# A change to a kernel

A Trainium2 kernel in raw Bass for eight cores. Each change is traced through the code before it is run; then its result is given, and at the end why.

## The inputs

From the reference program:

~~~python
kernel_name = 'mk_macaron_d2_jaxref_r8_1ef8f4'
~~~

The reference program's inputs, by name, type and shape, before any split over the cores:

~~~text
L0_attn_x: float32 [16, 512, 128]
L0_attn_in_proj_w: float32 [384, 128]
L0_attn_in_proj_b: float32 [384]
L0_attn_out_proj_w: float32 [128, 128]
L0_attn_out_proj_b: float32 [128]
L0_ffn_Wq: float32 [128, 128]
L0_ffn_Wk: float32 [128, 128]
L0_ffn_Wv: float32 [128, 128]
L0_ffn_Wo: float32 [128, 128]
L0_ffn_Wff: float32 [128, 128]
L1_attn_ln1_w: float32 [128]
L1_attn_ln1_b: float32 [128]
L1_attn_wq: float32 [128, 128]
L1_attn_bq: float32 [128]
L1_attn_wk: float32 [128, 128]
L1_attn_bk: float32 [128]
L1_attn_wv: float32 [128, 128]
L1_attn_bv: float32 [128]
L1_attn_wo: float32 [128, 128]
L1_attn_bo: float32 [128]
L1_attn_ln2_w: float32 [128]
L1_attn_ln2_b: float32 [128]
L1_attn_fc_w: float32 [128, 512]
L1_attn_fc_b: float32 [512]
L1_attn_proj_w: float32 [512, 128]
L1_attn_proj_b: float32 [128]
L1_ffn_w_gate: float32 [352, 128]
L1_ffn_w_up: float32 [352, 128]
L1_ffn_w_down: float32 [128, 352]
~~~

## The kernel

This version passes the check below. Parts that the changes do not touch are left out, as marked.

~~~python
from contextlib import ExitStack
import numpy as np
import concourse.bass as bass
from concourse import mybir
from concourse.alu_op_type import AluOpType as ALU
ACT = mybir.ActivationFunctionType
AX = mybir.AxisListType
F32 = mybir.dt.float32
BF16 = mybir.dt.bfloat16
U32 = mybir.dt.uint32
CORES = 8
P = 128
BATCHES, SEQ, D = 16, 512, 128
NB = BATCHES // CORES
NT = SEQ // P
H, DH = 16, 8
HG = 4
NG = H // HG
EW = DH + 1
VW = 32
PARTS = 3
# ... lines 22 to 25 left out
EPS_DEN = 1e-6
# ... lines 27 to 32 left out
MLP = 512
FF = 352
# ... lines 35 to 102 left out
STAGE1_PE = """
# ... lines 104 to 123 left out
    f_av:2.6 f_xT:3 f_av:2.7 f_scores:2.38 f_q:3 f_k:3 f_scores:2.39 f_v:3 f_scores:2.40-45 f_av:2.8-9
    f_scores:2.46-54 f_av:2.10 f_scores:2.55-56 f_av:2.11 f_scores:2.57-62 f_av:2.12 f_scores:2.63 f_av:2.13
    f_scores:3.0-6 f_av:2.14 f_scores:3.7-8 f_av:2.15 f_scores:3.9-12 wo:2 f_scores:3.13-14 f_av:3.0 zT:2
    f_scores:3.15-17 f_av:3.1 ff:2 f_scores:3.18-20 f_av:3.2-3 f_scores:3.21-30 f_av:3.4-5 f_scores:3.31-38 f_av:3.6
# ... lines 128 to 176 stand in the diff
        name, at = text.split(":")
        n, _, indices = at.partition(".")
        first, _, last = indices.partition("-")
# ... lines 180 to 183 left out
    for step in steps(STAGE1_PE):
        if step[0] in RING_STEPS:
            banks[step] = len(banks) % RING
    return banks
def macaron(nc,
# ... lines 189 to 193 left out
    with ExitStack() as ctx:
        x = ctx.enter_context(nc.sbuf_tensor("x", [P, NB * NT * D], F32))
        ident = ctx.enter_context(nc.sbuf_tensor("ident", [P, P], F32))
        neg_half = ctx.enter_context(nc.sbuf_tensor("neg_half", [P, NT], F32))
# ... lines 198 to 200 left out
        x_loaded = [ctx.enter_context(nc.semaphore(f"x_loaded{i}")) for i in range(NB)]
        ident_done, consts = (ctx.enter_context(nc.semaphore(name)) for name in ("ident_done", "consts"))
        with nc.Block() as block:
# ... lines 204 to 209 left out
            def _(pool):
                pool.memset(ident[:, :], 0.0).then_inc(consts, 1)
# ... lines 212 to 237 left out
def attention_layers(nc, env, qx, ffn_weights, attn_weights, fp4_weights, wT, wdT, x_loaded):
    x, ident, neg_half, ident_done, consts, used = env
    wq_in, wk_in, wv_in, wo_in, wff_in = ffn_weights
    inw, inb, outw, outb = attn_weights
    with ExitStack() as ctx:
        def sb(name, shape, dt=F32):
            return ctx.enter_context(nc.sbuf_tensor(name, shape, dt))
        def sem(name):
            used.append(ctx.enter_context(nc.semaphore(name)))
            return used[-1]
# ... lines 248 to 250 left out
        def bank(step, n, i=0):
# ... lines 252 to 266 left out
        stats_done, bn_done, vare_done, rstd_done, xn_done, xT_pe, xT_done = (
            sem(name) for name in ("stats_done", "bn_done", "vare_done", "rstd_done", "xn_done", "xT_pe", "xT_done"))
        proj_pe = {w: sem(f"proj_pe_{w}") for w in "qkv"}
        part1, part2, part3, rest_done, spilled = (
            {w: sem(f"{name}_{w}") for w in "qk"} for name in ("part1", "part2", "part3", "rest_done", "spilled"))
# ... lines 272 to 282 left out
        f_loaded, f_wo_loaded, f_permuted, vs_zeroed = (
            sem(name) for name in ("f_loaded", "f_wo_loaded", "f_permuted", "vs_zeroed"))
        f_v_done, f_sc_pe, f_max_done, f_exp_done = (
            sem(f"f_{name}") for name in ("v_done", "sc_pe", "max_done", "exp_done"))
        f_inv_done, f_vs_done, f_av_pe, f_u_done = (
            sem(f"f_{name}") for name in ("inv_done", "vs_done", "av_pe", "u_done"))
        f_wo_pe, f_zT_pe, f_zT_done, f_ff_pe = (sem(f"f_{name}") for name in ("wo_pe", "zT_pe", "zT_done", "ff_pe"))
        f_z_done, f_ssq_done, f_ssq_bounded, f_rn_done = (
            [sem(f"f_{name}{i}") for i in range(2)] for name in ("z_done", "ssq_done", "ssq_bounded", "rn_done"))
        f_gelu_done, f_x_updated = sem("f_gelu_done"), sem("f_x_updated")
# ... lines 293 to 305 left out
        a_loaded, a_turned_pe, masks_done, a_wt_done, va_ones, minus_done, minus_rows = (
            sem(name) for name in ("a_loaded", "a_turned_pe", "masks_done", "a_wt_done", "va_ones",
                                   "minus_done", "minus_rows"))
        a_v_done, a_max_pe, a_max_done = sem("a_v_done"), sem("a_max_pe"), sem("a_max_done")
        padded = sem("padded")
        a_mp1, a_mp2, a_mp3, a_mp4 = (sem(f"a_{name}") for name in ("mpart1", "mrest_done", "mpart2", "mpart3"))
        a_mT_pe, a_mT_done = sem("a_mT_pe"), sem("a_mT_done")
        a_mrow = [sem(f"a_mrow{g}") for g in range(NG)]
        a_sc_pe, a_exp_done, a_causal_done, a_av_pe, a_u_done = (
            sem(f"a_{name}") for name in ("sc_pe", "exp_done", "causal_done", "av_pe", "u_done"))
        a_uT_pe, a_rden_done, a_cx_done = sem("a_uT_pe"), sem("a_rden_done"), sem("a_cx_done")
        a_cT_pe, a_cT_done, a_wo_pe = sem("a_cT_pe"), sem("a_cT_done"), sem("a_wo_pe")
        a_biased_done, a_x_updated = sem("a_biased_done"), sem("a_x_updated")
        stacked = [[sem(f"stacked{i}_{c}") for c in range(len(STACK_HEADS))] for i in range(NB)]
# ... lines 320 to 330 left out
        def _(sp):
# ... lines 332 to 345 left out
            def rows_of_minus_one():
                sp.wait_ge(minus_done, 1)
                sp.wait_ge(padded, 2 * NB)
                for t in ks:
                    sp.dma_start(t[MROW:P, :, :], minus[:, :].unsqueeze(1).broadcast_to([PARTS, H, SEQ])).then_inc(minus_rows, 16)
# ... lines 351 to 494 left out
        def _(act):
            act.wait_ge(consts, CONSTS)
            act.activation(warm[:, :], neg_half[:, :], ACT.Exp)
            def f_exps(n, r):
# ... lines 499 to 502 left out
                act.activation(pt[q % NBUF][:, j, i * SEQ:(i + 1) * SEQ], bank("f_scores", n, r), ACT.Exp,
                               bias=f_negmax[:, r % 16:r % 16 + 1],
# ... lines 505 to 545 left out
            def a_first_part(n, w):
# ... lines 547 to 550 left out
                act.activation(parts[w][:, 0, :], bank(f"a_{w}", n), ACT.Identity,
                               bias=(a_bq if w == "q" else a_bk)[:, 0:1]).then_inc(part1[w], 1)
# ... lines 553 to 613 left out
        def _(dve):
# ... lines 615 to 681 left out
                dve.tensor_copy(f_z[:, :, :], bank("wo", n).rearrange("p (t d) -> p t d", d=D)).then_inc(f_z_done[0], 1)
# ... lines 683 to 694 left out
            def q_stats():
# ... lines 696 to 807 left out
        def _(pe):
            pe.wait_ge(ident_done, 1)
            freed = {}
            def take(step, n, i, semaphore, value):
                at = banks[step, n, i]
                if at in freed:
                    pe.wait_ge(*freed[at])
                freed[at] = (semaphore, value)
                return ps_ring[:, at, :]
            def turn(dst, src, done):
                for t in range(NT):
                    last = pe.transpose(dst[:, t * P:(t + 1) * P], src(t), ident[:, :])
                last.then_inc(done, 1)
# ... lines 821 to 1008 left out
def fp4_weight_buffers(ctx, nc, used, space):
    def sb(name, shape):
        return ctx.enter_context(nc.sbuf_tensor(f"w4_{name}", shape, F32))
# ... lines 1012 to 1019 left out
def w4_load(queue, w4, w_gate, w_up, w_down):
    raw, loaded = w4["raw"], w4["loaded"]
    queue.wait_ge(w4["zeroed"], 1)
    for m, w in enumerate((w_gate, w_up)):
# ... lines 1024 to 1026 left out
        queue.dma_start(raw[0:LAST, base + (CH - 1) * D:base + CH * D], w[(CH - 1) * P:FF, :]).then_inc(loaded, 16)
    queue.dma_start(raw[:, DOWN:COLS], w_down).then_inc(loaded, 16)
def w4_quantise(dve, w4):
    raw, y, magic, amax, scale, inv, chain = (
# ... lines 1031 to 1036 left out
    dve.tensor_reduce(amax[:, :, 0], blocks(raw), AX.X, ALU.max, apply_absolute_value=True).then_inc(chain, 1)
    dve.wait_ge(chain, 1)
    dve.tensor_scalar(scale[:, :, :], amax[:, :, :], 1.0 / FP4_MAX, SCALE_MIN, ALU.mult, ALU.max).then_inc(chain, 1)
    dve.wait_ge(chain, 2)
    dve.tensor_scalar(inv[:, :, :], amax[:, :, :], TIE_DOWN / FP4_MAX, TIE_DOWN * SCALE_MIN,
                      ALU.mult, ALU.max).then_inc(chain, 1)
    dve.wait_ge(chain, 3)
    dve.reciprocal(inv[:, :, :], inv[:, :, :]).then_inc(chain, 1)
    dve.wait_ge(chain, 4)
    dve.tensor_tensor(blocks(y), blocks(raw), over(inv), ALU.mult).then_inc(chain, 1)
# ... lines 1047 to 1050 left out
    dve.tensor_scalar(magic[:, :], magic[:, :], 1.0, MAGIC, ALU.max, ALU.mult).then_inc(chain, 1)
    dve.wait_ge(chain, 7)
    dve.tensor_tensor(y[:, :], y[:, :], magic[:, :], ALU.add).then_inc(chain, 1)
    dve.wait_ge(chain, 8)
    dve.tensor_tensor(y[:, :], y[:, :], magic[:, :], ALU.subtract).then_inc(chain, 1)
    dve.wait_ge(chain, 9)
    dve.tensor_tensor(blocks(y), blocks(y), over(scale), ALU.mult).then_inc(chain, 1)
# ... lines 1058 to 1068 left out
def w4_copy(dve, w4, banks, wT, wdT):
    copied = w4["copied"]
    dve.wait_ge(w4["turned"], 3)
    for m in range(2):
        dve.tensor_copy(wT[:, m * FF:(m + 1) * FF], banks[m][:, 0:FF]).then_inc(copied, 1)
# ... lines 1074 to 1080 left out
    for name, shape in (("bnst", [P, NT, 6]), ("mv", [P, NT, 2]), ("vare", [P, NT]), ("rstd", [P, NT]),
                        ("amax", [P, XB, 1]), ("scale", [P, XB, 1]), ("over", [P, XB, 1]), ("inv", [P, XB, 1]),
                        ("T0", [P, SEQ])):
# ... lines 1084 to 1092 left out
def x_stats(dve, qx, n):
# ... lines 1094 to 1101 left out
    dve.tensor_scalar(qx["vare"][:, :], qx["mv"][:, :, 1], EPS_LN, None, ALU.add).then_inc(qx["vare_done"], 1)
# ... lines 1103 to 1107 left out
def x_normalise(dve, qx, n):
# ... lines 1109 to 1111 left out
    for t in range(NT):
        dve.tensor_scalar(qx["xn"][:, t * D:(t + 1) * D], qx["x"][:, batch_cols(n, t)], qx["mv"][:, t, 0:1],
                          qx["rstd"][:, t:t + 1], ALU.subtract, ALU.mult).then_inc(qx["xn_done"], 1)
def x_scales(dve, qx, n, i):
# ... lines 1116 to 1121 left out
    if i == 1:
        dve.wait_ge(qx["amax_done"], n + 1)
        dve.tensor_scalar(qx["over"][:, :, :], qx["amax"][:, :, :], TIE_DOWN / FP4_MAX, TIE_DOWN * SCALE_MIN,
                          ALU.mult, ALU.max).then_inc(qx["over_done"], 1)
    if i == 2:
        dve.wait_ge(qx["over_done"], n + 1)
        dve.reciprocal(qx["inv"][:, :, :], qx["over"][:, :, :]).then_inc(qx["inv_done"], 1)
def x_divide(pool, qx, n):
# ... lines 1130 to 1132 left out
    pool.tensor_scalar(qx["scale"][:, :, :], qx["amax"][:, :, :], 1.0 / FP4_MAX, SCALE_MIN,
                       ALU.mult, ALU.max).then_inc(qx["scale_done"], 1)
    pool.wait_ge(qx["inv_done"], n + 1)
    pool.tensor_tensor(x_blocks(qx["y"]), x_blocks(qx["xn"]), x_over(qx["inv"]), ALU.mult).then_inc(qx["divided"], 1)
def x_round(dve, qx, n, i):
# ... lines 1138 to 1142 left out
    if i == 1:
        dve.wait_ge(qx["exponent"], n + 1)
        dve.tensor_scalar(m[:, :], m[:, :], 1.0, MAGIC, ALU.max, ALU.mult).then_inc(qx["magic"], 1)
    if i == 2:
        dve.wait_ge(qx["magic"], n + 1)
        dve.tensor_tensor(y[:, :], y[:, :], m[:, :], ALU.add).then_inc(qx["shifted"], 1)
# ... lines 1149 to 1151 left out
def x_rescale(pool, qx, n):
# ... lines 1153 to 1156 left out
    pool.tensor_tensor(x_blocks(qx["q"]), x_blocks(qx["y"]), x_over(qx["scale"]), ALU.mult).then_inc(qx["quantised"], 1)
def fp4_and_linear_layers(nc, env, qx, wT, wdT, out, stored, l_weights):
    x, ident, neg_half, ident_done, consts, used = env
    (ln1_w, ln1_b, wq_in, bq_in, wk_in, bk_in, wv_in, bv_in, wo_in, bo_in, ln2_w, ln2_b, fc_w, fc_b, proj_w,
     proj_b) = l_weights
    with ExitStack() as ctx:
        def sb(name, shape, dt=F32):
            return ctx.enter_context(nc.sbuf_tensor(f"s2_{name}", shape, dt))
        def sem(name):
            used.append(ctx.enter_context(nc.semaphore(f"s2_{name}")))
            return used[-1]
        def ps(name):
            return ctx.enter_context(nc.psum_tensor(f"s2_{name}", [P, SEQ], F32))
# ... lines 1170 to 1175 stand in the diff
        qx["T1"] = sb("x_T1", [P, SEQ])
        silu = [sb(f"silu{i}", [P, FF]) for i in range(2)]
        h, hy, hm, hq = ([sb(f"{name}{i}", [P, FF]) for i in range(NT)] for name in ("h", "hy", "hm", "hq"))
        h_amax, h_scale, h_over, h_inv = (
            [sb(f"{name}{i}", [P, HB, 1]) for i in range(NT)] for name in ("h_amax", "h_scale", "h_over", "h_inv"))
        hqT = [sb(f"hqT{i}", [P, CH * P]) for i in range(2)]
        minus_magic_done = sem("minus_magic_done")
        h_amax_done, h_scale_done, h_over_done, h_inv_done = (
            sem(name) for name in ("h_amax_done", "h_scale_done", "h_over_done", "h_inv_done"))
        h_divided, h_exponent, h_magic, h_shifted, h_rounded, h_quantised = (
            sem(name) for name in ("h_divided", "h_exponent", "h_magic", "h_shifted", "h_rounded", "h_quantised"))
        gateup_pe, silu_done, h_done = sem("gateup_pe"), sem("silu_done"), sem("h_done")
        hT_pe, hT_done, down_pe, q_x_updated = sem("hT_pe"), sem("hT_done"), sem("down_pe"), sem("q_x_updated")
        wraw, wqkv = sb("wraw", [P, 3, D]), sb("wqkv", [P, 3, D])
        wo, wfc, wproj = sb("wo", [P, D]), sb("wfc", [P, MLP]), sb("wproj", [P, MCH, D])
# ... lines 1191 to 1193 left out
        bias, ones = sb("bias", [PARTS, BIASES * D], BF16), sb("ones", [PARTS, P], BF16)
        l_bnst = [sb(f"l_bnst{i}", [P, NT, 6]) for i in range(3)]
        l_mv = [sb(f"l_mv{i}", [P, NT, 2]) for i in range(3)]
        l_vare, l_rstd, l_shift = ([sb(f"l_{name}{i}", [P, NT]) for i in range(3)] for name in ("vare", "rstd", "shift"))
        normed = sb("normed", [P, NB * NT * D])
        z, z2 = sb("z", [P, NT * D]), sb("z2", [P, NT * D])
# ... lines 1200 to 1211 stand in the diff
            sem(name) for name in ("loaded", "cols_loaded", "permuted", "ones_done", "split_done", "bias_done"))
        l_stats_done, l_bn_done, l_vare_done, l_rstd_done, l_shift_done, applied = (
            [sem(f"l_{name}{i}") for i in range(3)]
# ... lines 1215 to 1224 stand in the diff
        def over(small, count):
            return small.broadcast_to([P, count, QB])
        def blocks(t):
            return t[:, :].rearrange("p (b q) -> p b q", q=QB)
        def multiply1(eng, n, t):
# ... lines 1230 to 1246 stand in the diff
            for i, w in enumerate((wq_in, wk_in, wv_in)):
                sp.dma_start(wraw[:, i, :], w).then_inc(loaded, 16)
            with nc.allow_non_contiguous_dma(reason="a bias by dim, then head"):
# ... lines 1250 to 1259 left out
            sp.dma_start(wo[:, :], wo_in).then_inc(cols_loaded, 16)
# ... lines 1261 to 1263 left out
            for i in range(BIASES):
                sp.dma_start(bias[:, i * D:(i + 1) * D], bparts[i:i + 1, :, :]).then_inc(bias_done, 16)
            for i in range(NB):
                sp.wait_ge(q_x_updated, NB + i + 1)
                sp.dma_start(out[i].rearrange("(t p) d -> p t d", p=P),
                             x[:, cols(i, 0, NT)].rearrange("p (t d) -> p t d", d=D)).then_inc(stored, 16)
            sp.wait_ge(stored, 16 * NB)
        @block.gpsimd
# ... lines 1272 to 1279 stand in the diff
                if n >= 1:
                    pool.wait_ge(h_quantised, j + 1 - NT)
                pool.tensor_scalar(h_scale[t][:, :, :], h_amax[t][:, :, :], 1.0 / FP4_MAX, SCALE_MIN,
                                   ALU.mult, ALU.max).then_inc(h_scale_done, 1)
                pool.wait_ge(h_inv_done, j + 1)
                pool.tensor_tensor(blocks(hy[t]), blocks(h[t]), over(h_inv[t][:, :, :], HB),
                                   ALU.mult).then_inc(h_divided, 1)
            def scale_h(n, t):
# ... lines 1288 to 1292 left out
                pool.tensor_tensor(blocks(hq[t]), blocks(hy[t]), over(h_scale[t][:, :, :], HB),
                                   ALU.mult).then_inc(h_quantised, 1)
# ... lines 1295 to 1297 left out
                    pool.wait_ge(applied[i], NT * n)
                pool.tensor_tensor(l_rstd[i][:, :], l_vare[i][:, :], neg_half[:, :], ALU.pow).then_inc(l_rstd_done[i], 1)
            def features(n, t):
# ... lines 1301 to 1320 stand in the diff
                    pool.wait_ge(l_x_updated, n)
                pool.tensor_tensor(x_plus[:, :], x[:, cols(n, 0, NT)], x1[n][:, :], ALU.add).then_inc(x_plus_done, 1)
            pool.wait_ge(consts, CONSTS)
            for step, n, t in steps(STAGE2_POOL):
                if step == "q_scale":
                    x_rstd(pool, qx, n)
                if step == "divide_x":
                    x_divide(pool, qx, n)
                if step == "scale_x":
                    x_rescale(pool, qx, n)
                if step == "divide_h":
                    divide_h(n, t)
                if step == "scale_h":
                    scale_h(n, t)
                if step == "l_scale":
                    l_ln_scale(n, t)
                if step == "features":
                    features(n, t)
                if step == "mult1":
# ... lines 1340 to 1349 stand in the diff
        def _(act):
            act.wait_ge(minus_magic_done, 1)
            def q_turned_x(n):
# ... lines 1353 to 1355 left out
                act.activation(qx[f"T{n % 2}"][:, :], ps_turn[:, :], ACT.Copy).then_inc(qx["T_done"], 1)
            def q_silu(n, t):
                j = NT * n + t
# ... lines 1359 to 1365 stand in the diff
                               scale=MAGIC).then_inc(h_magic, 1)
            def q_turned_h(n, t):
                j = NT * n + t
# ... lines 1369 to 1371 left out
                act.activation(hqT[t % 2][:, 0:(CH - 1) * P], ps_hT[:, 0:(CH - 1) * P], ACT.Copy)
                act.activation(hqT[t % 2][0:LAST, (CH - 1) * P:CH * P],
                               ps_hT[0:LAST, (CH - 1) * P:CH * P], ACT.Copy).then_inc(hT_done, 1)
# ... lines 1375 to 1385 left out
            def l_turned_z(n):
# ... lines 1387 to 1391 left out
                act.activation(xnT[:, :], ps_turn[:, :], ACT.Identity, bias=ln_col[:, 1:2],
                               scale=ln_col[:, 0:1]).then_inc(zT_done, 1)
            def l_project(n, t):
                act.wait_ge(qkv_pe, NT * n + t + 1)
                if n >= 1:
                    act.wait_ge(f_done, NT * (n - 1) + t + 1)
# ... lines 1398 to 1412 stand in the diff
                    act.wait_ge(fc_pe, MCH * n)
                act.activation(z2T[:, :], ps_turn[:, :], ACT.Identity, bias=ln_col[:, 3:4],
                               scale=ln_col[:, 2:3]).then_inc(z2T_done, 1)
            def l_gelu(n, c):
# ... lines 1417 to 1419 left out
                act.activation(gT[:, c, :], ps_pair[c % 2][:, :], ACT.Gelu, bias=fcb[:, c:c + 1]).then_inc(gelu_done, 1)
            for step, n, t in steps(STAGE2_ACT):
                if step == "q_xT":
# ... lines 1423 to 1444 left out
        def _(dve):
            def stats(n, bnst, mv, vare, src, stats_done, bn_done, vare_done, free, count):
                if count > 0:
                    dve.wait_ge(free, count)
# ... lines 1449 to 1454 left out
                dve.tensor_scalar(vare[:, :], mv[:, :, 1], EPS_LN, None, ALU.add).then_inc(vare_done, 1)
            def l_stats(n, i, src):
                stats(n, l_bnst[i], l_mv[i], l_vare[i], src, l_stats_done[i], l_bn_done[i], l_vare_done[i],
                      applied[i], NT * n)
            def q_stats(n):
                if n >= NB:
                    dve.wait_ge(l_x_updated, n - NB + 1)
                x_stats(dve, qx, n)
            def stats_of_x(n):
                dve.wait_ge(q_x_updated, n + 1)
                l_stats(n, 0, lambda t: x[:, cols(n, t)])
            def stats_of_normed(n):
                dve.wait_ge(applied[0], NT * (n + 1))
                l_stats(n, 1, lambda t: normed[:, cols(n, t)])
            def h_multiply(n, t):
                j = NT * n + t
# ... lines 1471 to 1477 stand in the diff
                if n >= 1:
                    dve.wait_ge(h_scale_done, j + 1 - NT)
                dve.tensor_reduce(h_amax[t][:, :, 0], blocks(h[t]), AX.X, ALU.max,
                                  apply_absolute_value=True).then_inc(h_amax_done, 1)
            def h_max_over(n, t):
                dve.wait_ge(h_amax_done, NT * n + t + 1)
                dve.tensor_scalar(h_over[t][:, :, :], h_amax[t][:, :, :], TIE_DOWN / FP4_MAX, TIE_DOWN * SCALE_MIN,
                                  ALU.mult, ALU.max).then_inc(h_over_done, 1)
            def h_invert(n, t):
                dve.wait_ge(h_over_done, NT * n + t + 1)
                dve.reciprocal(h_inv[t][:, :, :], h_over[t][:, :, :]).then_inc(h_inv_done, 1)
            def h_exponents(n, t):
                dve.wait_ge(h_divided, NT * n + t + 1)
                dve.tensor_scalar(hm[t][:, :].bitcast(U32), hy[t][:, :].bitcast(U32), EXPONENT, None,
                                  ALU.bitwise_and).then_inc(h_exponent, 1)
            def h_shift(n, t):
                dve.wait_ge(h_magic, NT * n + t + 1)
                dve.scalar_tensor_tensor(out=hy[t][:, :], in0=hm[t][:, :], scalar=MAGIC, in1=hy[t][:, :],
                                         op0=ALU.add, op1=ALU.add).then_inc(h_shifted, 1)
            def h_round(n, t):
# ... lines 1498 to 1500 left out
            def q_update_x(n):
                dve.wait_ge(down_pe, NT * (n + 1))
                xc = x[:, cols(n, 0, NT)]
                dve.scalar_tensor_tensor(out=xc, in0=ps_down[:, :], scalar=0.5, in1=xc,
                                         op0=ALU.mult, op1=ALU.add).then_inc(q_x_updated, 1)
# ... lines 1506 to 1522 left out
            def l_apply(n):
                dve.wait_ge(l_rstd_done[0], n + 1)
                for t in range(NT):
                    dve.tensor_scalar(normed[:, cols(n, t)], x[:, cols(n, t)], l_mv[0][:, t, 0:1], l_rstd[0][:, t:t + 1],
                                      ALU.subtract, ALU.mult).then_inc(applied[0], 1)
            def l_shift_of(n, i):
                dve.wait_ge(l_rstd_done[i], n + 1)
                dve.scalar_tensor_tensor(out=l_shift[i][:, :], in0=l_mv[i][:, :, 0], scalar=-1.0, in1=l_rstd[i][:, :],
                                         op0=ALU.mult, op1=ALU.mult).then_inc(l_shift_done[i], 1)
            def sum1(n, t):
# ... lines 1533 to 1551 stand in the diff
            def stats_of_x1(n):
                dve.wait_ge(x1_done, n + 1)
                l_stats(n, 2, lambda t: x1[n][:, t * D:(t + 1) * D])
            def l_update_x(n):
# ... lines 1556 to 1562 stand in the diff
                if step == "bias":
                    bias_parts()
                if step == "q_stats":
                    q_stats(n)
                if step == "q_apply":
                    x_normalise(dve, qx, n)
                if step == "scales_x":
                    x_scales(dve, qx, n, t)
                if step == "round_x":
# ... lines 1572 to 1590 left out
                if step == "l_apply":
                    l_apply(n)
                if step == "z_stats":
                    stats_of_normed(n)
                if step == "shift":
                    l_shift_of(n, t)
                if step == "mult1":
                    multiply1(dve, n, t)
                if step == "sum1":
# ... lines 1600 to 1609 stand in the diff
                    stats_of_x1(n)
                if step == "l_x":
                    l_update_x(n)
        @block.tensor
        def _(pe):
            pe.wait_ge(ident_done, 1)
            free = {}
            def take(bank, semaphore, value):
                if bank in free:
                    pe.wait_ge(*free[bank])
                free[bank] = (semaphore, value)
            def turn(src, done):
                for t in range(NT):
                    last = pe.transpose(ps_turn[:, t * P:(t + 1) * P], src[:, t * D:(t + 1) * D], ident[:, :])
                last.then_inc(done, 1)
            def q_turn_x(n):
                take("turn", qx["T_done"], n + 1)
                pe.wait_ge(qx["quantised"], n + 1)
# ... lines 1628 to 1636 stand in the diff
            def q_turn_h(n, t):
                j = NT * n + t
                take("hT", hT_done, j + 1)
                pe.wait_ge(h_quantised, j + 1)
                for c in range(CH):
                    rows = P if c < CH - 1 else LAST
                    last = pe.transpose(ps_hT[0:rows, c * P:(c + 1) * P], hq[t][:, c * P:c * P + rows], ident[:, :])
# ... lines 1644 to 1653 left out
            def l_turn_z(n):
                take("turn", zT_done, n + 1)
                pe.wait_ge(applied[1], NT * (n + 1))
                turn(z, zT_pe)
            def l_qkv(n, t):
                take(t % 2, v_done, NT * n + t + 1)
# ... lines 1660 to 1675 stand in the diff
                    pe.wait_ge(cols_loaded, 16 * COL_LOADS)
                pe.wait_ge(attT_done, n + 1)
                for t in range(NT):
                    pe.matmul(ps_out[:, t * D:(t + 1) * D], attT[:, t * P:(t + 1) * P], wo[:, :], start=True, stop=False)
                    last = pe.matmul(ps_out[:, t * D:(t + 1) * D], ones[:, :], bias[:, 3 * D:4 * D],
                                     start=False, stop=True)
                last.then_inc(wo_pe, 1)
            def l_turn_z2(n):
                take("turn", z2T_done, n + 1)
# ... lines 1685 to 1703 left out
            for step, n, t in steps(STAGE2_PE):
                if step == "q_xT":
                    q_turn_x(n)
                if step == "gateup":
                    q_gate_up(n, t)
                if step == "hT":
                    q_turn_h(n, t)
                if step == "down":
                    q_down(n, t)
                if step == "zT":
# ... lines 1714 to 1721 stand in the diff
                    l_turn_z2(n)
                if step == "fc":
                    l_fc(n, t)
                if step == "proj":
# ... lines 1726 to 1733 left out
def kernel(**inputs):
# ... lines 1735 to 1738 left out
    for name in _INS:
        a = np.ascontiguousarray(inputs[name])
        shape = (NB, SEQ, D) if name == "L0_attn_x" else a.shape
# ... lines 1742 to 1749 left out
~~~

## The check

Each version is built for the chip and then run in the instruction-level simulator with its race detector on. The run must end, and the outputs must be finite and agree with the reference within bounds. A version can fail by a data race, a semaphore race, a deadlock, NaN or inf, wrong values, a read of memory that it has not written, or a refusal by the build. The simulator fills memory that was never written with NaN and refuses most reads of bytes that still belong to an earlier tile.

## Change 1, to the kernel above

~~~diff
--- before.py
+++ after.py
@@ -128,49 +128,51 @@
     f_scores:3.39 f_av:3.7 f_scores:3.40-46 f_av:3.8-9 f_scores:3.47-54 f_av:3.10 f_scores:3.55-57 f_av:3.11
     f_scores:3.58-62 f_av:3.12 f_scores:3.63 f_av:3.13-15 wo:3 zT:3 ff:3 q_xT:0
 """
+GATE_UP_BANKS = (("gate", "up"), (0, 1))
+PE_SUMS = (1, 3)
 XB, HB, MCH = NT * D // QB, FF // QB, MLP // P
 ROW_LOADS, COL_LOADS = 8, 8
 BIASES = 5
 STAGE2_POOL = """
-    q_scale:1 divide_x:1 divide_h:0.0 scale_h:0.0 divide_h:0.1 scale_x:1 divide_h:0.2-3 scale_h:0.1-3 divide_h:1.0-2
-    scale_h:1.0-2 divide_h:1.3 l_scale:0.0 scale_h:1.3 l_scale:0.1 l_scale:1.0-1 features:0.0-3 mult1:0.1 mult1:0.3
-    mult2:0.1 mult2:0.3 features:1.0-3 den:0 mult1:1.1 divide:0 mult1:1.3 mult2:1.1 mult2:1.3 x_plus:0 l_scale:0.2
-    den:1 divide:1 l_scale:1.2 x_plus:1 q_scale:2 divide_x:2 scale_x:2 q_scale:3 divide_x:3 divide_h:2.0-1 scale_x:3
-    scale_h:2.0 divide_h:2.2 scale_h:2.1 divide_h:2.3 scale_h:2.2-3 divide_h:3.0-1 scale_h:3.0 divide_h:3.2
-    scale_h:3.1 divide_h:3.3 scale_h:3.2-3
+    q_scale:1 divide_x:1 divide_h:0.0 scale_x:1 divide_h:0.1-2 scale_h:0.0 divide_h:0.3 scale_h:0.1-2 divide_h:1.0
+    scale_h:0.3 scale_h:1.0 divide_h:1.1-2 l_scale:0.0 scale_h:1.1 divide_h:1.3 scale_h:1.2-3 l_scale:0.1 l_scale:1.0
+    features:0.0-1 l_scale:1.1 features:0.2 features:0.3 dprod:0 mult1:0.2 qn:0 features:1.0-1 features:1.2
+    features:1.3 dprod:1 mult1:1.2 qn:1 l_scale:0.2 x_plus:0 l_scale:1.2 q_scale:2 divide_x:2 x_plus:1 scale_x:2
+    q_scale:3 divide_x:3 divide_h:2.0-1 scale_x:3 scale_h:2.0 divide_h:2.2-3 scale_h:2.1-2 divide_h:3.0 scale_h:2.3
+    divide_h:3.1-2 scale_h:3.0-1 divide_h:3.3 scale_h:3.2-3
 """
 STAGE2_ACT = """
-    silu:0.0-1 magic:0.0 silu:0.2-3 q_xT:1 hT:0.0 magic:0.1 silu:1.0 magic:0.2-3 silu:1.1 hT:0.1 silu:1.2 hT:0.2
-    magic:1.0 silu:1.3 magic:1.1 hT:0.3 magic:1.2 hT:1.0-1 magic:1.3 hT:1.2-3 z:0 zT:0 project:0.0-2 z:1 project:0.3
-    zT:1 project:1.0-3 attT:0 z2:0 z2T:0 attT:1 gelu:0.0-3 z2:1 z2T:1 gelu:1.0-3 q_xT:2 silu:2.0-1 magic:2.0 silu:2.2
-    magic:2.1 silu:2.3 hT:2.0 q_xT:3 magic:2.2 hT:2.1 magic:2.3 silu:3.0 hT:2.2 silu:3.1 hT:2.3 magic:3.0 silu:3.2
-    magic:3.1 silu:3.3 hT:3.0 magic:3.2 hT:3.1 magic:3.3 hT:3.2-3
+    silu:0.0-2 magic:0.0 silu:0.3 magic:0.1 q_xT:1 magic:0.2 hT:0.0 silu:1.0 hT:0.1 magic:0.3 silu:1.1 hT:0.2 silu:1.2
+    magic:1.0 hT:0.3 silu:1.3 magic:1.1-2 hT:1.0 magic:1.3 hT:1.1-3 z:0 zT:0 project:0.0-3 z:1 zT:1 project:1.0-3
+    attT:0 z2:0 z2T:0 gelu:0.0-1 attT:1 gelu:0.2-3 z2:1 z2T:1 gelu:1.0-3 q_xT:2 silu:2.0-2 magic:2.0 silu:2.3
+    magic:2.1 q_xT:3 magic:2.2 silu:3.0 hT:2.0-1 magic:2.3 silu:3.1-2 magic:3.0 silu:3.3 hT:2.2 magic:3.1 hT:2.3
+    magic:3.2 hT:3.0-1 magic:3.3 hT:3.2-3
 """
 STAGE2_DVE = """
-    q_stats:1 q_apply:1 scales_x:1.0 h:0.0 scales_x:1.1 h_max:0.0 scales_x:1.2 h_over:0.0 operands:0 h_inv:0.0
-    round_x:1.0 h:0.1 h_exponent:0.0 h_max:0.1 round_x:1.1 h_shift:0.0 h_over:0.1 round_x:1.2 h_round:0.0 round_x:1.3
-    h:0.2 h_inv:0.1 h_max:0.2 bias:0 h:0.3 h_over:0.2 h_max:0.3 h_exponent:0.1 h_over:0.3 h_inv:0.2-3 h_shift:0.1
-    h_exponent:0.2 h_round:0.1 h:1.0 h_exponent:0.3 h_shift:0.2 h_max:1.0 h_shift:0.3 h:1.1 h_round:0.2-3 h_over:1.0
-    h_max:1.1 h_inv:1.0 h_over:1.1 h:1.2 h_inv:1.1 h_max:1.2 h_exponent:1.0-1 h_over:1.2 h_inv:1.2 h_shift:1.0 h:1.3
-    h_shift:1.1 h_exponent:1.2 h_round:1.0-1 h_shift:1.2 h_max:1.3 h_round:1.2 h_over:1.3 q_x:0 h_inv:1.3 l_stats:0
-    h_exponent:1.3 h_shift:1.3 l_apply:0 h_round:1.3 z_stats:0 shift:0.1 q_x:1 l_stats:1 l_apply:1 z_stats:1 shift:1.1
-    mult1:0.0 sum1:0.0 mult1:0.2 sum1:0.1-2 mult2:0.0 sum1:0.3 sum2:0.0 mult2:0.2 sum2:0.1-3 mult1:1.0 sum1:1.0
-    mult1:1.2 invert:0 sum1:1.2 mult2:1.0 sum1:1.1 sum2:1.0 mult2:1.2 sum1:1.3 x1:0 sum2:1.2 x1_stats:0 sum2:1.1
-    sum2:1.3 shift:0.2 invert:1 x1:1 x1_stats:1 shift:1.2 l_x:0 q_stats:2 q_apply:2 scales_x:2.0-2 round_x:2.0-3 l_x:1
-    q_stats:3 q_apply:3 scales_x:3.0-2 h:2.0 h_max:2.0 h_over:2.0 round_x:3.0 h_inv:2.0 round_x:3.1 h:2.1
-    h_exponent:2.0 h_max:2.1 round_x:3.2 h_shift:2.0 h_over:2.1 h_round:2.0 h_inv:2.1 round_x:3.3 h:2.2 h_exponent:2.1
-    h_max:2.2 h_over:2.2 h_shift:2.1 h_inv:2.2 h_round:2.1 h:2.3 h_exponent:2.2 h_max:2.3 h_over:2.3 h_inv:2.3
-    h_shift:2.2 h_round:2.2 h_exponent:2.3 h_shift:2.3 h:3.0 h_round:2.3 h_max:3.0 h_over:3.0 h_inv:3.0 h:3.1
-    h_max:3.1 h_exponent:3.0 h_over:3.1 h_inv:3.1 h_shift:3.0 h:3.2 h_exponent:3.1 h_max:3.2 h_round:3.0 h_shift:3.1
-    h_over:3.2 h:3.3 h_inv:3.2 h_max:3.3 h_round:3.1 h_exponent:3.2 h_over:3.3 h_shift:3.2 h_inv:3.3 h_round:3.2 q_x:2
-    h_exponent:3.3 h_shift:3.3 h_round:3.3 q_x:3
+    q_stats:1 q_apply:1 scales_x:1.0-2 h:0.0 h_max:0.0 h_over:0.0 h_inv:0.0 round_x:1.0-3 h:0.1 h_max:0.1 h_over:0.1
+    h_inv:0.1 bias:0 operands:0 h_exponent:0.0 h:0.2 h_max:0.2 h_shift:0.0 h_over:0.2 h_round:0.0 h_inv:0.2
+    h_exponent:0.1 h:0.3 h_max:0.3 h_shift:0.1 h_over:0.3 h_round:0.1 h_inv:0.3 h_exponent:0.2 h_shift:0.2 h_round:0.2
+    h:1.0 h_max:1.0 h_over:1.0 h_inv:1.0 h_exponent:0.3 h_shift:0.3 h_round:0.3 h:1.1 h_max:1.1 h_over:1.1 h_inv:1.1
+    h_exponent:1.0 h:1.2 h_max:1.2 h_shift:1.0 h_over:1.2 h_round:1.0 h_inv:1.2 q_x:0 l_stats:0 h_exponent:1.1 h:1.3
+    h_max:1.3 h_shift:1.1 h_over:1.3 h_round:1.1 h_inv:1.3 l_apply:0 h_exponent:1.2 h_shift:1.2 h_round:1.2
+    h_exponent:1.3 h_shift:1.3 h_round:1.3 z_stats:0 shift:0.1 q_x:1 l_stats:1 l_apply:1 z_stats:1 shift:1.1 mult1:0.1
+    mult1:0.0 ksum:0 sum1:0.0 mult1:0.3 den:0.0-2 sum1:0.2 mult2:0.1 mult2:0.0 mult2:0.3 mult2:0.2 mult1:1.1 mult1:1.0
+    ksum:1 sum1:1.0 mult1:1.3 x1:0 x1_stats:0 den:1.0-2 sum1:1.2 mult2:1.1 mult2:1.0 mult2:1.3 mult2:1.2 shift:0.2
+    x1:1 x1_stats:1 shift:1.2 l_x:0 q_stats:2 q_apply:2 scales_x:2.0-2 round_x:2.0-3 l_x:1 q_stats:3 h:2.0 h_max:2.0
+    h_over:2.0 h_inv:2.0 q_apply:3 scales_x:3.0-2 h:2.1 h_max:2.1 h_over:2.1 h_inv:2.1 round_x:3.0-3 h_exponent:2.0
+    h:2.2 h_max:2.2 h_shift:2.0 h_over:2.2 h_round:2.0 h_inv:2.2 h_exponent:2.1 h:2.3 h_max:2.3 h_shift:2.1 h_over:2.3
+    h_round:2.1 h_inv:2.3 h_exponent:2.2 h_shift:2.2 h_round:2.2 h:3.0 h_max:3.0 h_over:3.0 h_inv:3.0 h_exponent:2.3
+    h_shift:2.3 h_round:2.3 h:3.1 h_max:3.1 h_over:3.1 h_inv:3.1 h_exponent:3.0 h:3.2 h_max:3.2 h_shift:3.0 h_over:3.2
+    h_round:3.0 h_inv:3.2 h_exponent:3.1 h:3.3 h_max:3.3 h_shift:3.1 h_over:3.3 h_round:3.1 h_inv:3.3 h_exponent:3.2
+    h_shift:3.2 h_round:3.2 q_x:2 h_exponent:3.3 h_shift:3.3 h_round:3.3 q_x:3
 """
 STAGE2_PE = """
-    gateup:0.0-3 q_xT:1 hT:0.0 gateup:1.0 down:0.0 gateup:1.1 hT:0.1 down:0.1 gateup:1.2 hT:0.2 down:0.2 gateup:1.3
-    hT:0.3 down:0.3 hT:1.0-1 down:1.0 hT:1.2 down:1.1-2 hT:1.3 down:1.3 zT:0 qkv:0.0-3 zT:1 qkv:1.0-3 attT:0 wo:0
-    z2T:0 attT:1 fc:0.0-1 wo:1 proj:0.0 fc:0.2-3 proj:0.1-3 z2T:1 fc:1.0-3 proj:1.0-3 q_xT:2 gateup:2.0-3 hT:2.0
-    q_xT:3 down:2.0 hT:2.1 gateup:3.0 down:2.1 hT:2.2 gateup:3.1 down:2.2 hT:2.3 gateup:3.2 down:2.3 gateup:3.3
-    hT:3.0-1 down:3.0 hT:3.2 down:3.1 hT:3.3 down:3.2-3
+    gateup:0.0-2 q_xT:1 gateup:0.3 hT:0.0 gateup:1.0 down:0.0 hT:0.1-2 gateup:1.1-2 hT:0.3 down:0.1-3 gateup:1.3
+    hT:1.0-1 down:1.0 hT:1.2 down:1.1 hT:1.3 down:1.2-3 zT:0 qkv:0.0-3 zT:1 qkv:1.0-3 sum1:0.1 sum1:0.3 attT:0.1
+    attT:0.0 attT:0.3 attT:0.2 sum1:1.1 sum1:1.3 wo:0 z2T:0 fc:0.0-3 attT:1.1 attT:1.0 attT:1.3 attT:1.2 wo:1
+    proj:0.0-3 z2T:1 fc:1.0-2 proj:1.0 fc:1.3 proj:1.1-3 q_xT:2 gateup:2.0-3 q_xT:3 hT:2.0 gateup:3.0 hT:2.1
+    gateup:3.1 down:2.0 hT:2.2 gateup:3.2-3 down:2.1 hT:2.3 hT:3.0 down:2.2-3 hT:3.1 down:3.0 hT:3.2 down:3.1 hT:3.3
+    down:3.2-3
 """
 def steps(order):
     for text in order.split():
@@ -1170,6 +1172,7 @@
         ps_gate, ps_up, ps_hT, ps_down = ps("gate"), ps("up"), ps("hT"), ps("down")
         ps_turn, ps_out = ps("turn_bank"), ps("out_bank")
         ps_pair = [ps(f"pair{i}") for i in range(2)]
+        gate_banks, up_banks = (ps_gate, ps_pair[0]), (ps_up, ps_pair[1])
         minus_magic = sb("minus_magic", [P, 1])
         for name in ("xn", "y", "m", "q"):
             qx[name] = sb(f"x_{name}", [P, NT * D])
@@ -1200,12 +1203,14 @@
         xnT, z2T, attT = sb("xnT", [P, SEQ]), sb("z2T", [P, SEQ]), sb("attT", [P, SEQ])
         below, e, r = sb("below", [P, 2, 2 * D]), sb("e", [P, NT, 2 * D]), sb("r", [P, NT, 2 * D])
         f = [sb(f"f{i}", [P, NT, 2, 1, D]) for i in range(NB)]
-        va = [sb(f"va{i}", [P, NT, EW, 1, H]) for i in range(NB)]
-        prod = [sb(f"prod{i}", [P, EW * DH * H]) for i in range(NT)]
-        kv = [sb(f"kv{i}", [P, 1, EW, DH]) for i in range(NT)]
-        sums = sb("att_sums", [P, NT, H, EW])
-        den, rden = sb("den", [P, NT * H, 1]), sb("rden", [P, NT * H, 1])
-        att = sb("att", [P, NT * D])
+        va = [sb(f"va{i}", [P, NT, DH, H]) for i in range(NB)]
+        prod = [sb(f"prod{i}", [P, DH * D]) for i in range(NT)]
+        kv = [sb(f"kv{i}", [P, DH, DH]) for i in range(NT)]
+        for name, t in zip(("gate", "up"), PE_SUMS):
+            kv[t] = {"gate": ps_gate, "up": ps_up}[name][:, 0:DH * DH].rearrange("p (e d) -> p e d", d=DH)
+        ksum, dprod, qn = ([sb(f"{name}{i}", shape) for i in range(NB)] for name, shape in (
+            ("ksum", [P, NT, DH]), ("dprod", [P, NT * H, DH]), ("qn", [P, NT * H, DH])))
+        den, dene, rden = ([sb(f"{name}{i}", [P, NT * H]) for i in range(NB)] for name in ("den", "dene", "rden"))
         x1 = [sb(f"x1_{i}", [P, NT * D]) for i in range(NB)]
         gT, x_plus = sb("gT", [P, MCH, SEQ]), sb("x_plus", [P, NT * D])
         loaded, cols_loaded, permuted, ones_done, split_done, bias_done = (
@@ -1215,10 +1220,11 @@
             for name in ("stats_done", "bn_done", "vare_done", "rstd_done", "shift_done", "applied"))
         zT_pe, zT_done, qkv_pe, below_done, er_done, v_done, f_done = (
             sem(name) for name in ("zT_pe", "zT_done", "qkv_pe", "below_done", "er_done", "v_done", "f_done"))
-        mult1_done, kv_done, mult2_done, out_done = (
-            [sem(f"{name}{i}") for i in range(NT)] for name in ("mult1_done", "kv_done", "mult2_done", "out_done"))
-        den_done, rden_done, att_done, attT_pe, attT_done, wo_pe, x1_done = (
-            sem(name) for name in ("den_done", "rden_done", "att_done", "attT_pe", "attT_done", "wo_pe", "x1_done"))
+        mult1_done, kv_done, mult2_done, attT_pe = (
+            [sem(f"{name}{i}") for i in range(NT)] for name in ("mult1_done", "kv_done", "mult2_done", "attT_pe"))
+        ksum_done, dprod_done, den_done, dene_done, rden_done, qn_done, attT_done, wo_pe, x1_done = (
+            sem(name) for name in ("ksum_done", "dprod_done", "den_done", "dene_done", "rden_done", "qn_done",
+                                   "attT_done", "wo_pe", "x1_done"))
         z2T_pe, z2T_done, fc_pe, gelu_done, proj_pe, x_plus_done, l_x_updated = (
             sem(name) for name in ("z2T_pe", "z2T_done", "fc_pe", "gelu_done", "proj_pe", "x_plus_done", "l_x_updated"))
         cols = batch_cols
@@ -1230,17 +1236,28 @@
             eng.wait_ge(f_done, NT * n + t + 1)
             eng.wait_ge(v_done, NT * n + t + 1)
             if n >= 1:
-                eng.wait_ge(out_done[t], n)
-            shape = [P, EW, DH, H]
-            eng.tensor_tensor(prod[t][:, :].rearrange("p (e d h) -> p e d h", e=EW, d=DH),
-                              f[n][:, t, 1, :, :].rearrange("p o (d h) -> p o d h", d=DH).broadcast_to(shape),
-                              va[n][:, t, :, :, :].broadcast_to(shape), ALU.mult).then_inc(mult1_done[t], 1)
+                eng.wait_ge(attT_pe[t], n)
+            keys = f[n][:, t, 1, 0, :].rearrange("p (d h) -> p d h", d=DH)
+            if t in PE_SUMS:
+                shape = [P, H, DH, DH]
+                eng.tensor_tensor(prod[t][:, :].rearrange("p (h e d) -> p h e d", h=H, e=DH),
+                                  keys.rearrange("p d h -> p h d").unsqueeze(2).broadcast_to(shape),
+                                  va[n][:, t, :, :].rearrange("p e h -> p h e").unsqueeze(3).broadcast_to(shape),
+                                  ALU.mult).then_inc(mult1_done[t], 1)
+            else:
+                shape = [P, DH, DH, H]
+                eng.tensor_tensor(prod[t][:, :].rearrange("p (e d h) -> p e d h", e=DH, d=DH),
+                                  keys.unsqueeze(1).broadcast_to(shape),
+                                  va[n][:, t, :, :].unsqueeze(2).broadcast_to(shape),
+                                  ALU.mult).then_inc(mult1_done[t], 1)
         def multiply2(eng, n, t):
             eng.wait_ge(kv_done[t], n + 1)
-            shape = [P, H, EW, DH]
-            eng.tensor_tensor(prod[t][:, :].rearrange("p (h e d) -> p h e d", h=H, e=EW),
-                              f[n][:, t, 0, :, :].rearrange("p o (h d) -> p h o d", d=DH).broadcast_to(shape),
-                              kv[t][:, :, :, :].broadcast_to(shape), ALU.mult).then_inc(mult2_done[t], 1)
+            eng.wait_ge(qn_done, n + 1)
+            shape = [P, DH, H, DH]
+            eng.tensor_tensor(prod[t][:, :].rearrange("p (d h e) -> p d h e", d=DH, h=H),
+                              qn[n][:, t * H:(t + 1) * H, :].rearrange("p h d -> p d h").unsqueeze(3).broadcast_to(shape),
+                              kv[t][:, :, :].rearrange("p e d -> p d e").unsqueeze(2).broadcast_to(shape),
+                              ALU.mult).then_inc(mult2_done[t], 1)
         block = ctx.enter_context(nc.Block())
         @block.sync
         def _(sp):
@@ -1272,8 +1289,6 @@
         def _(pool):
             pool.memset(minus_magic[:, :], -MAGIC).then_inc(minus_magic_done, 1)
             pool.memset(ones[:, :], 1.0).then_inc(ones_done, 1)
-            for t in va:
-                pool.memset(t[:, :, DH, :, :], 1.0).then_inc(ones_done, 1)
             def divide_h(n, t):
                 j = NT * n + t
                 pool.wait_ge(h_amax_done, j + 1)
@@ -1301,20 +1316,18 @@
                 pool.wait_ge(er_done, NT * n + t + 1)
                 pool.tensor_tensor(f[n][:, t, :, 0, :], e[:, t, :].rearrange("p (a c) -> p a c", a=2),
                                    r[:, t, :].rearrange("p (a c) -> p a c", a=2), ALU.add).then_inc(f_done, 1)
-            def denominators(n):
-                for t in range(NT):
-                    pool.wait_ge(out_done[t], n + 1)
-                if n >= 1:
-                    pool.wait_ge(rden_done, n)
-                pool.tensor_scalar(den[:, :, 0], sums[:, :, :, DH].rearrange("p t h -> p (t h)"), EPS_DEN, None,
-                                   ALU.add).then_inc(den_done, 1)
-            def divide(n):
+            def denominator_products(n):
+                pool.wait_ge(ksum_done, n + 1)
+                shape = [P, NT, H, DH]
+                pool.tensor_tensor(dprod[n][:, :, :].rearrange("p (t h) d -> p t h d", t=NT),
+                                   f[n][:, :, 0, 0, :].rearrange("p t (h d) -> p t h d", d=DH),
+                                   ksum[n][:, :, :].unsqueeze(2).broadcast_to(shape), ALU.mult).then_inc(dprod_done, 1)
+            def normalise_queries(n):
                 pool.wait_ge(rden_done, n + 1)
-                if n >= 1:
-                    pool.wait_ge(attT_pe, n)
-                pool.tensor_tensor(att[:, :].rearrange("p (a d) -> p a d", d=DH),
-                                   sums[:, :, :, 0:DH].rearrange("p t h d -> p (t h) d"),
-                                   rden[:, :, :].broadcast_to([P, NT * H, DH]), ALU.mult).then_inc(att_done, 1)
+                pool.tensor_tensor(qn[n][:, :, :].rearrange("p (t h) d -> p t h d", t=NT),
+                                   f[n][:, :, 0, 0, :].rearrange("p t (h d) -> p t h d", d=DH),
+                                   rden[n][:, :].rearrange("p (t h) -> p t h", t=NT).unsqueeze(3).broadcast_to(
+                                       [P, NT, H, DH]), ALU.mult).then_inc(qn_done, 1)
             def add_x1(n):
                 pool.wait_ge(x1_done, n + 1)
                 if n >= 1:
@@ -1340,10 +1353,10 @@
                     multiply1(pool, n, t)
                 if step == "mult2":
                     multiply2(pool, n, t)
-                if step == "den":
-                    denominators(n)
-                if step == "divide":
-                    divide(n)
+                if step == "dprod":
+                    denominator_products(n)
+                if step == "qn":
+                    normalise_queries(n)
                 if step == "x_plus":
                     add_x1(n)
         @block.scalar
@@ -1359,7 +1372,7 @@
                 act.wait_ge(gateup_pe, j + 1)
                 if j >= 2:
                     act.wait_ge(h_done, j - 1)
-                act.activation(silu[t % 2][:, :], ps_gate[:, 0:FF], ACT.Silu).then_inc(silu_done, 1)
+                act.activation(silu[t % 2][:, :], gate_banks[t % 2][:, 0:FF], ACT.Silu).then_inc(silu_done, 1)
             def q_magic(n, t):
                 act.wait_ge(h_exponent, NT * n + t + 1)
                 act.activation(hm[t][:, :], hm[t][:, :], ACT.Relu, bias=minus_magic[:, 0:1],
@@ -1398,15 +1411,16 @@
                 bank = ps_pair[t % 2]
                 act.activation(below[:, t % 2, :], bank[:, 0:2 * D], ACT.Relu, scale=-1.0).then_inc(below_done, 1)
                 act.activation(r[:, t, :], bank[:, 0:2 * D], ACT.Relu)
-                act.activation(va[n][:, t, 0:DH, 0, :], bank[:, 2 * D:3 * D].rearrange("p (e h) -> p e h", h=H),
+                act.activation(va[n][:, t, :, :], bank[:, 2 * D:3 * D].rearrange("p (e h) -> p e h", h=H),
                                ACT.Copy).then_inc(v_done, 1)
                 act.wait_ge(below_done, NT * n + t + 1)
                 act.activation(e[:, t, :], below[:, t % 2, :], ACT.Exp, scale=-1.0).then_inc(er_done, 1)
             def l_turned_att(n):
-                act.wait_ge(attT_pe, n + 1)
+                for t in range(NT):
+                    act.wait_ge(attT_pe[t], n + 1)
                 if n >= 1:
                     act.wait_ge(wo_pe, n)
-                act.activation(attT[:, :], ps_turn[:, :], ACT.Copy).then_inc(attT_done, 1)
+                act.activation(attT[:, :], ps_hT[:, :], ACT.Copy).then_inc(attT_done, 1)
             def l_turned_z2(n):
                 act.wait_ge(z2T_pe, n + 1)
                 if n >= 1:
@@ -1471,7 +1485,7 @@
                 dve.wait_ge(silu_done, j + 1)
                 if n >= 1:
                     dve.wait_ge(h_divided, j + 1 - NT)
-                dve.tensor_tensor(h[t][:, :], silu[t % 2][:, :], ps_up[:, 0:FF], ALU.mult).then_inc(h_done, 1)
+                dve.tensor_tensor(h[t][:, :], silu[t % 2][:, :], up_banks[t % 2][:, 0:FF], ALU.mult).then_inc(h_done, 1)
             def h_max(n, t):
                 j = NT * n + t
                 dve.wait_ge(h_done, j + 1)
@@ -1533,19 +1547,22 @@
                 dve.wait_ge(mult1_done[t], n + 1)
                 if n >= 1:
                     dve.wait_ge(mult2_done[t], n)
-                dve.tensor_reduce(kv[t][:, 0, :, :], prod[t][:, :].rearrange("p (e d h) -> p e d h", e=EW, d=DH),
+                dve.tensor_reduce(kv[t][:, :, :], prod[t][:, :].rearrange("p (e d h) -> p e d h", e=DH, d=DH),
                                   AX.X, ALU.add).then_inc(kv_done[t], 1)
-            def sum2(n, t):
-                dve.wait_ge(mult2_done[t], n + 1)
-                if n >= 1:
-                    dve.wait_ge(att_done, n)
-                dve.tensor_reduce(sums[:, t, :, :], prod[t][:, :].rearrange("p (h e d) -> p h e d", h=H, e=EW),
-                                  AX.X, ALU.add).then_inc(out_done[t], 1)
-            def invert(n):
-                dve.wait_ge(den_done, n + 1)
-                if n >= 1:
-                    dve.wait_ge(att_done, n)
-                dve.reciprocal(rden[:, :, :], den[:, :, :]).then_inc(rden_done, 1)
+            def key_sums(n):
+                dve.wait_ge(f_done, NT * (n + 1))
+                dve.tensor_reduce(ksum[n][:, :, :], f[n][:, :, 1, 0, :].rearrange("p t (d h) -> p t d h", d=DH),
+                                  AX.X, ALU.add).then_inc(ksum_done, 1)
+            def denominators(n, i):
+                if i == 0:
+                    dve.wait_ge(dprod_done, n + 1)
+                    dve.tensor_reduce(den[n][:, :], dprod[n][:, :, :], AX.X, ALU.add).then_inc(den_done, 1)
+                if i == 1:
+                    dve.wait_ge(den_done, n + 1)
+                    dve.tensor_scalar(dene[n][:, :], den[n][:, :], EPS_DEN, None, ALU.add).then_inc(dene_done, 1)
+                if i == 2:
+                    dve.wait_ge(dene_done, n + 1)
+                    dve.reciprocal(rden[n][:, :], dene[n][:, :]).then_inc(rden_done, 1)
             def l_add_attention(n):
                 dve.wait_ge(wo_pe, n + 1)
                 dve.tensor_tensor(x1[n][:, :], ps_out[:, :], normed[:, cols(n, 0, NT)], ALU.add).then_inc(x1_done, 1)
@@ -1556,7 +1573,6 @@
                 dve.wait_ge(proj_pe, n + 1)
                 dve.wait_ge(x_plus_done, n + 1)
                 dve.tensor_tensor(x[:, cols(n, 0, NT)], ps_down[:, :], x_plus[:, :], ALU.add).then_inc(l_x_updated, 1)
-            dve.wait_ge(ones_done, 1 + NB)
             for step, n, t in steps(STAGE2_DVE):
                 if step == "operands":
                     l_operands()
@@ -1600,10 +1616,10 @@
                     sum1(n, t)
                 if step == "mult2":
                     multiply2(dve, n, t)
-                if step == "sum2":
-                    sum2(n, t)
-                if step == "invert":
-                    invert(n)
+                if step == "ksum":
+                    key_sums(n)
+                if step == "den":
+                    denominators(n, t)
                 if step == "x1":
                     l_add_attention(n)
                 if step == "x1_stats":
@@ -1628,9 +1644,10 @@
                 turn(qx["q"], qx["T_pe"])
             def q_gate_up(n, t):
                 j = NT * n + t
-                take("gateup", h_done, j + 1)
+                for name in GATE_UP_BANKS[t % 2]:
+                    take(name, h_done, j + 1)
                 pe.wait_ge(qx["T_done"], n + 1)
-                for bank, m in ((ps_gate, 0), (ps_up, 1)):
+                for bank, m in ((gate_banks[t % 2], 0), (up_banks[t % 2], 1)):
                     last = pe.matmul(bank[:, 0:FF], qx[f"T{n % 2}"][:, t * P:(t + 1) * P],
                                      wT[:, m * FF:(m + 1) * FF], start=True, stop=True)
                 last.then_inc(gateup_pe, 1)
@@ -1660,16 +1677,28 @@
                 if n == 0 and t == 0:
                     pe.wait_ge(permuted, 3)
                     pe.wait_ge(bias_done, 16 * BIASES)
-                    pe.wait_ge(ones_done, 1 + NB)
+                    pe.wait_ge(ones_done, 1)
                 pe.wait_ge(zT_done, n + 1)
                 bank = ps_pair[t % 2]
                 pe.matmul(bank[:, 0:3 * D], xnT[:, t * P:(t + 1) * P],
                           wqkv[:, :, :].rearrange("p i d -> p (i d)"), start=True, stop=False)
                 pe.matmul(bank[:, 0:3 * D], ones[:, :], bias[:, 0:3 * D], start=False, stop=True).then_inc(qkv_pe, 1)
-            def l_turn_att(n):
-                take("turn", attT_done, n + 1)
-                pe.wait_ge(att_done, n + 1)
-                turn(att, attT_pe)
+            def l_sum_heads(n, t):
+                take({1: "gate", 3: "up"}[t], mult2_done[t], n + 1)
+                pe.wait_ge(mult1_done[t], n + 1)
+                bank = {1: ps_gate, 3: ps_up}[t]
+                for c in range(H):
+                    last = pe.matmul(bank[:, 0:DH * DH], ident[:, :], prod[t][:, c * DH * DH:(c + 1) * DH * DH],
+                                     start=(c == 0), stop=(c == H - 1))
+                last.then_inc(kv_done[t], 1)
+            def l_sum_and_turn(n, t):
+                if t == PE_SUMS[0]:
+                    take("hT", attT_done, n + 1)
+                pe.wait_ge(mult2_done[t], n + 1)
+                for c in range(DH):
+                    last = pe.matmul(ps_hT[:, t * P:(t + 1) * P], prod[t][:, c * D:(c + 1) * D], ident[:, :],
+                                     start=(c == 0), stop=(c == DH - 1))
+                last.then_inc(attT_pe[t], 1)
             def l_out(n):
                 take("out", x1_done, n + 1)
                 if n == 0:
@@ -1714,8 +1743,10 @@
                     l_turn_z(n)
                 if step == "qkv":
                     l_qkv(n, t)
+                if step == "sum1":
+                    l_sum_heads(n, t)
                 if step == "attT":
-                    l_turn_att(n)
+                    l_sum_and_turn(n, t)
                 if step == "wo":
                     l_out(n)
                 if step == "z2T":
~~~

### Trace

1. Hunks, in order.
 - Schedules: new GATE_UP_BANKS and PE_SUMS; four reordered step lists; `sum1` and `attT.t` on PE; `ksum`, `den.0-2` on DVE; `dprod`, `qn` on Pool.
 - Banks: `gate_banks`, `up_banks` pair gate/up with the two pair banks.
 - Buffers: `va` [P,4,8,16], `prod` 1024 wide, `kv[1]`, `kv[3]` as views of ps_gate, ps_up; `ksum`, `dprod`, `qn`, `den`, `dene`, `rden` per batch; `sums`, `att` gone.
 - Semaphores: `attT_pe` per t; `ksum_done`, `dprod_done`, `dene_done`, `qn_done` new; `out_done`, `att_done` gone.
 - multiply1/2, Pool memset of ones, Pool denominators, ACT silu/project/turned_att, DVE h_multiply/sum1/key_sums/denominators, the `ones_done` wait on DVE, PE gate_up/qkv/sum_heads/sum_and_turn, dispatch.

2. Gate/up banks. j=0 uses gate, up; j=1 pair 0, 1; j=2 takes gate and up with (h_done,1). `h_done` comes from the multiply that waited on `silu_done`, so both readers, ACT on the gate half and DVE on the up half, are finished. j=7 leaves (h_done,8) on keys 0 and 1; `take(t % 2, v_done, ...)` in l_qkv waits for it. Silu j waits `h_done >= j-1`, which frees silu[t%2]. l_fc's own take lines are left out, so its keys are not judged.

3. Can the head sums clobber gate? After j=6, gate and up hold (h_done,7). `sum1:0.1` waits that, and `sum1:1.1` waits mult2_done[1]>=1. gateup:2.0 waits mult2_done[1]>=2 and mult2_done[3]>=2. The DVE read of the kv view is therefore never concurrent with a PE write there.

4. Is every PSUM operand on a legal engine? `mult2` appears only in STAGE2_DVE, for all t. Pool's steps `mult1:0.2` and `1.2` touch SBUF only. multiply2 has one PSUM input (kv) and one SBUF input (qn), within the one-PSUM-input rule of the Trainium skill's page "PSUM — Partial Sum Buffer". Its patterns have three free dims, as the old ones had.

5. PE head sum arithmetic. For t=1, prod is (h e d), so chunk c is columns 64c..64c+63, c=0..15; ident.T @ chunk is the chunk, and the sum is kv[e,d]. start at c=0, stop at 15, the bank's only group. For t=0 and 2 the layout (e d h) is reduced over h with shape [P,8,8]. Both give the same quantity. `va` is fully written by ACT as [e,h], so the vanished ones column has no remaining reader, and the removed DVE wait goes with it. PE's `ones_done >= 1` is met by the one remaining increment.

6. Summing transpose. multiply2 writes (d h e); chunk c is d=c, 128 columns (h e). matmul(prod chunk as lhsT, ident) gives out[(h e), token], summed over d: the transposed attention in the old channel order. Question: four groups share ps_hT, and each start=True clears the bank's bits. They run 0.1, 0.0, 0.3, 0.2, each complete before the next begins, PE MATMULs being in program order; only bits are cleared, so finished columns keep their data. `take("hT",...)` is guarded by t==1, and order 0.1 / 1.1 is indeed first both times. At n=0 it waits hT_done 8, at n=1 attT_done 1; hT:2.0 waits attT_done 2. ACT waits all four `attT_pe[t]` before reading 512 columns, all written.

7. Denominator. The old value was sum over d of q[h,d] times sum over h of k[d,h], plus eps. Now ksum reduces (d h) over h, dprod multiplies by the queries, den reduces over d, dene adds EPS_DEN, rden inverts, and qn scales q before the product. Linear, so equal up to rounding. Shapes: den [P,64] from [P,64,8]; rden rearranged (t h) to [P,4,16,1] broadcast. Every DVE to DVE hop has a wait: den_done, dene_done; rden_done guards Pool.

8. prod reuse. multiply1 n=1 waits attT_pe[t]>=1, the last reader. multiply2 overwrites prod after kv_done[t], incremented by the summer that read it (PE for 1, 3; DVE for 0, 2). sum1 on DVE waits mult2_done[t]>=n before rewriting kv. Each of mult1_done and kv_done has a single incrementing engine. qn, den, ksum are per batch and never reused.

9. Deadlock, attention part. Pool: features:0.3, dprod:0, mult1:0.2, qn:0. DVE: mult1:0.1, 0.0, ksum:0 (f_done 4), sum1:0.0, mult1:0.3, den:0, sum1:0.2. dprod:0 needs ksum:0; den needs dprod; sum1:0.2 needs mult1:0.2; qn needs rden: all are ahead. DVE mult1:1.1 needs PE attT:0.1, which needs mult2:0.1, earlier. x1:0 needs wo:0, behind PE sum1:1.1 and 1.3, whose multiplies precede x1:0. Then shift:0.2 needs Pool l_scale:0.2 after qn:1, after den:1; fine.

10. ACT: attT:0 z2:0 z2T:0 gelu:0.0-1 attT:1. PE: fc:0.0-3 before attT:1.1; fc:0.3 needs at most gelu:0.1. wo:1 follows. l_scale:1.2 follows x_plus:0 on Pool, and x_plus:0 needs only x1:0. x_plus:1 sits between divide_x:2 and scale_x:2; l_x:1 comes after round_x:2 on DVE, and from DVE divide_x:2 needs only scales_x:2. No cycle.

11. Deadlock, FP4 part. First: gateup:0.3 after q_xT:1, needs scale_x:1, whose round_x:1.3 precedes h:0.1; silu:0.3 after magic:0.0, exponent 0.0 precedes h:0.2. Middle: PE hT:0.3 waits hT_done 3 and scale_h:0.3; ACT issues hT:0.2 before, Pool divide_h:1.0 needs h_inv:1.0, which precedes exponent 0.3. gateup:1.3 waits h_done 6 (h:1.1), after down:0.3, whose hT:0.3 copy precedes silu:1.3. Last: q_x:2 needs down:2.3, behind hT:3.0, which needs h_round:3.0, earlier on DVE; ACT magic:3.2 needs exponent 3.2, just before q_x:2. magic:3.3 follows hT:3.1, and PE's hT:3.1 follows down:2.3. All run out.

12. Space. Added: 256+4096+4096+1536=9984 bytes per partition; removed: sums 2304, att 2048, prod 2048, va 512, den/rden 512, kv 128, together 7552. Growth is about 2.4 KB; the total cannot be formed. PSUM still holds eight tensors.

13. Weighing: no ordering hole, illegal operand or layout mismatch was found. The riskiest new access is DVE reading kv in ps_gate/ps_up while PE reuses those banks; `take(..., mult2_done[t], n + 1)` closes it. The residual doubt lies in left-out takes and the space total. The version is forecast to pass.

Verdict before the run: it passes the check (chance of passing: 88 in 100).

### Result

The version passed the check.

## Why change 1 passed

A near version deadlocked:

~~~text
DeadlockException: Deadlock detected!
simulate(): machine quiescent with 26 timeline(s) still parked — deadlock:
  core 0 I-4585: parked on SemWait { wait: SyncWait { sync_type: semaphore, id: 235, ant_name: Some("s2_split_done"), wait_mode: sem_ge_imm, wait_value: Some(5), wait_reg: None }, receive_overhead_ns: 0 }
  core 0 I-4605: parked on SemWait { wait: SyncWait { sync_type: semaphore, id: 111, ant_name: Some("xq_scale_done"), wait_mode: sem_ge_imm, wait_value: Some(2), wait_reg: None }, receive_overhead_ns: 8 }
[cut]
~~~

From that version to this one:

~~~diff
--- before.py
+++ after.py
@@ -135,8 +135,10 @@
 BIASES = 5
 STAGE2_POOL = """
-    q_scale:1 scale_x:1 scale_h:0.0 scale_h:0.1-2 scale_h:0.3 scale_h:1.0 l_scale:0.0 scale_h:1.1 scale_h:1.2-3
-    l_scale:0.1 l_scale:1.0 features:0.0-1 l_scale:1.1 features:0.2 features:0.3 dprod:0 mult1:0.2 qn:0 features:1.0-1
-    features:1.2 features:1.3 dprod:1 mult1:1.2 qn:1 l_scale:0.2 x_plus:0 l_scale:1.2 q_scale:2 x_plus:1 scale_x:2
-    q_scale:3 scale_x:3 scale_h:2.0 scale_h:2.1-2 scale_h:2.3 scale_h:3.0-1 scale_h:3.2-3
+    q_scale:1 divide_x:1 divide_h:0.0 scale_x:1 divide_h:0.1-2 scale_h:0.0 divide_h:0.3 scale_h:0.1-2 divide_h:1.0
+    scale_h:0.3 scale_h:1.0 divide_h:1.1-2 l_scale:0.0 scale_h:1.1 divide_h:1.3 scale_h:1.2-3 l_scale:0.1 l_scale:1.0
+    features:0.0-1 l_scale:1.1 features:0.2 features:0.3 dprod:0 mult1:0.2 qn:0 features:1.0-1 features:1.2
+    features:1.3 dprod:1 mult1:1.2 qn:1 l_scale:0.2 x_plus:0 l_scale:1.2 q_scale:2 divide_x:2 x_plus:1 scale_x:2
+    q_scale:3 divide_x:3 divide_h:2.0-1 scale_x:3 scale_h:2.0 divide_h:2.2-3 scale_h:2.1-2 divide_h:3.0 scale_h:2.3
+    divide_h:3.1-2 scale_h:3.0-1 divide_h:3.3 scale_h:3.2-3
 """
 STAGE2_ACT = """
@@ -1691,5 +1693,5 @@
                 last.then_inc(kv_done[t], 1)
             def l_sum_and_turn(n, t):
-                if "hT" not in free or free["hT"] != (attT_done, n + 1):
+                if t == PE_SUMS[0]:
                     take("hT", attT_done, n + 1)
                 pe.wait_ge(mult2_done[t], n + 1)
~~~

The easiest place to break is the rewritten `STAGE2_POOL` string. `x_divide` and `divide_h` are called there only when a step names them, and they hold the printed increments of `xq_scale_done`, `divided`, `h_scale_done` and `h_divided`. The passing string keeps `divide_x:1`, `divide_x:2`, `divide_x:3` and all sixteen `divide_h` steps, each before its `scale_x` or `scale_h`.

The near version lists `q_scale:1 scale_x:1` with no divide step. The message shows `xq_scale_done` waited for at 2. The likely waiter is Pool in `x_rescale` for n=1, whose wait lines are left out. The increment it needs is in `x_divide`: `.then_inc(qx["scale_done"], 1)`. The rounding of batch 1 on DVE then likely starves too, so `bias:0`, which stands after `round_x:1.0-3`, is not reached. That explains `s2_split_done` waited for at 5, though its increments are not printed either. The rule, a wait whose increments are never issued cannot end, comes from the code and the message.

The other hunk is inert. The old condition on `free["hT"]` also took the bank once per batch, at `attT:0.1` and `attT:1.1`, just as `if t == PE_SUMS[0]:` does. The near version on a chip is not run.

The trace in hindsight. The forecast was right. Steps 9 to 11 decided it, by following waits through the four schedules; step 11 has `divide_h:1.0` after `h_inv:1.0` and step 10 places `divide_x:2`. The trace did not tally the divide steps against the scale steps, which is where the near version failed; the passing list has 3 and 16. The sums in step 12 recount to 9984 added and 7552 removed, a growth of 2432 bytes. Step 10 rested on the left-out take lines of `l_fc` and wait lines of `x_divide`, step 11 partly on those of `scale_h`. The result settles the open doubts of step 13 for this check: the SBUF space and the left-out takes.

To carry over. When a schedule string that selects which instructions an engine issues is rewritten, list for each waited semaphore the step that increments it and count that step for every batch and tile, before checking the order of the steps.
